# A change to a kernel

A Trainium2 kernel in raw Bass. Each change is traced through the code before it is run; then its result is given, and at the end why.

## The inputs

From the reference program:

~~~python
kernel_name = 'mk_gnn_resnorm_d4_gnn_r8_68a773'
~~~

The reference program's inputs, by name, type and shape:

~~~text
x: float32 [6250, 128]
src: int32 [106250]
dst: int32 [106250]
edge_type_8: int32 [106250]
edge_weight: float32 [106250]
L0_gnn_coef1: float32 [8, 4]
L0_gnn_bases1: float32 [4, 128, 128]
L0_gnn_loopw1: float32 [128, 128]
L0_gnn_bias1: float32 [128]
L0_gnn_coef2: float32 [8, 4]
L0_gnn_bases2: float32 [4, 128, 128]
L0_gnn_loopw2: float32 [128, 128]
L0_gnn_bias2: float32 [128]
L0_gnn_coef3: float32 [8, 4]
L0_gnn_bases3: float32 [4, 128, 128]
L0_gnn_loopw3: float32 [128, 128]
L0_gnn_bias3: float32 [128]
L1_gnn_W: float32 [128, 256]
L1_gnn_b: float32 [128]
L2_gnn_w1: float32 [8, 128, 128]
L2_gnn_sl1: float32 [128, 128]
L2_gnn_b1: float32 [128]
L2_gnn_w2: float32 [8, 128, 128]
L2_gnn_sl2: float32 [128, 128]
L2_gnn_b2: float32 [128]
L3_gnn_W: float32 [128, 256]
L3_gnn_b: float32 [128]
~~~

## The kernel

This version passes the check below. Parts that the changes do not touch are left out, as marked.

~~~python
import concourse.bass as bass
from concourse import mybir
from contextlib import ExitStack
F32 = mybir.dt.float32
BF16 = mybir.dt.bfloat16
I32 = mybir.dt.int32
ALU = mybir.AluOpType
ACT = mybir.ActivationFunctionType
AX = mybir.AxisListType
DVE = mybir.EngineType.DVE
SP = mybir.EngineType.SP
D = 128
N_NODES = 6250
N_EDGES = 106250
N_RELS = 8
N_BASES = 4
WIN = 16
KEYS = WIN * N_RELS
HALF = 8
RING = 2 * HALF
BLOCKS = 8
BLOCK = 104
TILES = BLOCKS * BLOCK
TURNS = TILES // RING
CHUNK = 512
SUB = CHUNK // D
CHUNKS = -(-N_NODES // CHUNK)
NP = CHUNKS * CHUNK
LAST = N_NODES - (CHUNKS - 1) * CHUNK
LAG = 4
PARTS = 3
MAX_PASSES = -(-N_NODES // WIN)
FAR = 100000.0
EPS = 1e-5
BUCKET = 64
BUCKETS = NP // BUCKET
PADS = N_EDGES // D
ROW = D + 2
GROUP = 4
GROUPS = TILES // GROUP
DEEP = 8
ROUNDS = GROUPS // DEEP
SPAN = 2 * BUCKET
TRASH = TILES * D
MAX_SWEEPS = BUCKETS
BLOCK_EDGES = HALF * D
BLOCKS_OF = NP // D
PAD_BUCKET = -(-N_NODES // BUCKET)
NATURAL = KEYS + WIN
THRESHOLDS = NATURAL + D
REL, MEAN = "relational", "mean"
LAYERS = [
    dict(kind=REL, src="x", lin=0, add=("x",), norm=False),
    dict(kind=REL, src="h", lin=1, add=("h",), norm=False),
    dict(kind=REL, src="h", lin=2, add=("h", "x"), norm=True),
    dict(kind=MEAN, mean=0, weighted=True, norm=True),
    dict(kind=REL, src="x", lin=3, add=(), norm=False),
    dict(kind=REL, src="h", lin=4, add=("x",), norm=True),
    dict(kind=MEAN, mean=1, weighted=False, norm=True),
]
REL_BEFORE = [sum(x["kind"] == REL for x in LAYERS[:n]) for n in range(len(LAYERS) + 1)]
MEAN_BEFORE = [sum(x["kind"] == MEAN for x in LAYERS[:n]) for n in range(len(LAYERS) + 1)]
NORM_BEFORE = [sum(x["norm"] for x in LAYERS[:n]) for n in range(len(LAYERS) + 1)]
NORMS = sum(x["norm"] for x in LAYERS)
KEPT_BEFORE = [sum(not x["norm"] for x in LAYERS[:n]) for n in range(len(LAYERS) + 1)]
def chunk_loop(eng, step):
    with eng.Fori(0, CHUNKS // 4) as i:
        for j in range(4):
            step(i * 4 + j, j, i)
    for c in range(CHUNKS // 4 * 4, CHUNKS):
        step(c, c % 4, c // 4)
def edge_passes(eng, P, more, before, turn, opened=None, moved=None):
    with eng.If(more > 0):
        with eng.Fori(0, more) as p:
            if opened:
                opened(p)
            with eng.Fori(0, TURNS) as i:
                turn(i, eng.snap(P * (before * TURNS) + p * TURNS + i))
            if moved:
                moved(p)
def edge_chunks(nc, eng, P, more, before, turn, round_end, step, last):
    def rounds(c):
        start = eng.value_load(round_end[0:1, bass.ds(c, 1)], min_val=0, max_val=TURNS)
        end = eng.value_load(round_end[0:1, bass.ds(c + 1, 1)], min_val=0, max_val=TURNS)
        with eng.If(start < end):
            with eng.Fori(0, end - start) as n:
                i = nc.s_assert_within(start + n, min_val=0, max_val=TURNS - 1,
                                       skip_runtime_bounds_check_because="rounds before end, which is TURNS at most")
                turn(i, eng.snap(P * (before * TURNS) + more * TURNS + i))
        return end
# ... lines 91 to 98 left out
def sum_sweeps(eng, left, turn, moved=None):
    with eng.If(left > 0):
        with eng.Fori(0, left) as p:
            with eng.Fori(0, ROUNDS) as i:
                turn(i, eng.snap(p * ROUNDS + i))
            if moved:
                moved(p)
# ... lines 106 to 118 left out
def is_chunk(c):
    return type(c) is not int or 0 <= c < CHUNKS
def cols(c):
    return bass.ds(c * CHUNK, CHUNK)
def build(nc, x, x_cols, src, src_cols, dst, etype, weight_cols, coefs, bases, loops, rel_ws, mean_ws, biases, mean_biases, out):
    with ExitStack() as ctx:
        def sb(name, shape, dt=F32):
            return ctx.enter_context(nc.sbuf_tensor(name, shape, dt))
        def bank(name):
            return ctx.enter_context(nc.psum_tensor(name, [128, 512], F32))
        def sem(name):
            return ctx.enter_context(nc.semaphore(name))
        tables = [nc.dram_tensor(f"h_table{n}", (NP, D), F32, kind="Internal").ap() for n in range(2)]
        sorted_rows = nc.dram_tensor("sorted_rows", (2 * TILES * D + 4 * D, ROW), F32, kind="Internal").ap()
        bucket_flat = nc.dram_tensor("bucket_flat", (TILES * D,), I32, kind="Internal").ap()
        off_flat = nc.dram_tensor("off_flat", (TILES * D,), I32, kind="Internal").ap()
# ... lines 135 to 137 left out
        nodes = {"x": xT, "h": hT}
        edges_i = sb("edges_i", [D, 3, BLOCKS * D], I32)
        dst_i, type_i = (edges_i[0:BLOCK, n, :].rearrange("p (c e) -> p c e", e=D) for n in range(2))
        srcT_i = edges_i[:, 2, 0:TILES + RING]
# ... lines 142 to 148 left out
        posT = sb("posT", [D, TILES])
        pos_i = sb("pos_i", [D, TILES], I32)
        first_window = sb("first_window", [1, TILES], I32)
        window = sb("window", [1, TILES], I32)
        passes = sb("passes", [1, 2], I32)
        round_end = sb("round_end", [1, CHUNKS + 1], I32)
        tile_i = sb("tile_i", [BLOCK, BLOCKS], I32)
        tile_round = sb("tile_round", [BLOCK, BLOCKS])
        chunk_end = sb("chunk_end", [BLOCK, CHUNKS])
        begun = sb("begun", [BLOCK, CHUNKS, BLOCKS])
        begun_last = sb("begun_last", [BLOCK, CHUNKS])
        chunk_round = sb("chunk_round", [CHUNKS, 1])
        span_row = sb("span_row", [1, 2])
        span_i = sb("span_i", [1, 2], I32)
        ident = sb("ident", [128, 128])
        ones = sb("ones", [128, 128])
        iota = sb("iota", [128, THRESHOLDS + BUCKETS])
        eps = sb("eps", [128, 1])
        lane = sb("lane", [128, 1])
        unused_i = sb("unused_i", [128, 4], I32)
        near_lane = sb("near_lane", [128, 1])
        edge_of = sb("edge_of", [128, GROUPS])
        zero = sb("zero", [128, 2 * BLOCKS_OF])
        basis = sb("basis", [D, 3, N_BASES, D])
# ... lines 173 to 184 left out
        ring = sb("ring", [D, DEEP * GROUP * ROW])
        rows_in = ring[:, 0:RING * D].rearrange("p (s d) -> p s d", d=D)
# ... lines 187 to 197 left out
        bucket_of = edges_i[0:BUCKETS, 0:2, 0:BLOCK_EDGES // 2]
        bucket_hot = ring[0:BUCKETS, RING * D:RING * D + BLOCK_EDGES]
        ranked = ring[0:BUCKETS, RING * D + BLOCK_EDGES:RING * D + 2 * BLOCK_EDGES]
        run = sb("run", [D, BLOCK_EDGES])
        before = run[:, 0:HALF * BUCKETS].rearrange("p (s b) -> p s b", b=BUCKETS)
# ... lines 203 to 235 left out
        SUM = [bank("sum0"), bank("sum1")]
        MSG = [bank("msg0"), bank("msg1")]
        LIN = [bank("lin0"), bank("lin1")]
        IOTA = bank("iota_ps")
        AGG = bank("agg")
        COUNTED = LIN[0]
        consts_set = sem("consts_set")
        src_in, dst_in, type_in, wgt_in = sem("src_in"), sem("dst_in"), sem("type_in"), sem("wgt_in")
        weights_in, late_weights_in = sem("weights_in"), sem("late_weights_in")
        dve_step = sem("dve_step")
        src_cast, key_set, low_set = sem("src_cast"), sem("key_set"), sem("low_set")
        turned_in = sem("turned_in")
        tables_set = sem("tables_set")
        row_read = sem("row_read")
        passes_set = sem("passes_set")
        gathered = [sem(f"gathered{s}") for s in range(RING)]
        onehot_ready = [sem(f"onehot_ready{q}") for q in range(4)]
        summed = [sem(f"summed{q}") for q in range(4)]
        evacuated = [sem(f"evacuated{q}") for q in range(4)]
        messaged = [sem(f"messaged{h}") for h in range(2)]
        added = sem("added")
        pass_moved = sem("pass_moved")
        waits_passed = sem("waits_passed")
        window_set = sem("window_set")
        win_in = [sem(f"win_in{q}") for q in range(4)]
        src_flat_in, flats_set, flats_out = sem("src_flat_in"), sem("flats_set"), sem("flats_out")
        bucket_in = [sem(f"bucket_in{h}") for h in range(2)]
        bucket_used = [sem(f"bucket_used{h}") for h in range(2)]
        rank_step, ranked_set, pos_summed, pos_kept = sem("rank_step"), sem("ranked_set"), sem("pos_summed"), sem("pos_kept")
        totals_set, totals_in = sem("totals_set"), sem("totals_in")
# ... lines 266 to 301 left out
        rows_dma = [sem(f"rows_dma{j}") for j in range(2)]
        back_turned, x_kept = sem("back_turned"), sem("x_kept")
        block = ctx.enter_context(nc.Block())
        X_LOADS = ((0, 3), (3, 6), (6, 9), (9, CHUNKS))
        def dma_before(l, j):
            return l * len(range(j, CHUNKS, 2))
        OPENED = 16
        GATHER_PASS = 16 * TURNS
        def count(P, p, layers_before, i):
            return P * (layers_before * TURNS) + p * TURNS + i
        def apart(eng):
            eng.sem_inc(waits_passed, 1)
        def store(eng, l, c, j):
            eng.wait_ge(rows_ready, c + (l * CHUNKS + 5))
            if l < len(LAYERS) - 1:
                eng.dma_start(tables[l % 2][cols(c), :].rearrange("(k p) d -> p k d", p=D),
                              rows[:, j, :, :]).then_inc(rows_dma[j], 16)
            elif type(c) is int and c == CHUNKS - 1:
                eng.dma_start(out[c * CHUNK:N_NODES, :], rows[0:LAST, j, 0, :]).then_inc(rows_dma[j], 16)
            else:
                eng.dma_start(out[cols(c), :].rearrange("(k p) d -> p k d", p=D),
                              rows[:, j, :, :]).then_inc(rows_dma[j], 16)
        @block.sync
        def _(sp):
            block_of = "(c p e) -> p c e"
            sp.dma_start(dst_i, dst.rearrange(block_of, p=BLOCK, e=D)).then_inc(dst_in, 16)
            sp.dma_start(srcT_i, src_cols).then_inc(src_in, 16)
            sp.dma_start(type_i, etype.rearrange(block_of, p=BLOCK, e=D)).then_inc(type_in, 16)
            for n, (c, c_end) in enumerate(X_LOADS):
                sp.dma_start(xT[:, c * CHUNK:c_end * CHUNK], x_cols[:, c * CHUNK:c_end * CHUNK]).then_inc(x_in[n], 16)
            sp.wait_ge(key_set, 1)
            sp.dma_start(bucket_i, src[0:TILES * D].rearrange(block_of, p=BLOCK, e=D)).then_inc(src_flat_in, 16)
            sp.wait_ge(flats_set, 2)
            sp.dma_start(off_flat.rearrange(block_of, p=BLOCK, e=D), off_i).then_inc(flats_out, 16)
            sp.dma_start(bucket_flat.rearrange(block_of, p=BLOCK, e=D), bucket_i).then_inc(flats_out, 16)
            sp.wait_ge(flats_out, 32)
            def load_flat(row, to, landed, h, first):
                sp.dma_start(to[:, h, :], row[bass.ds(first * D, to.shape[2])].partition_broadcast(to.shape[0]))\
                  .then_inc(landed[h], 16)
            with sp.Fori(0, 2 * TURNS) as n:
                for h in range(2):
                    sp.wait_ge(bucket_used[h], n + 1)
                    load_flat(bucket_flat, bucket_of, bucket_in, h, n * HALF + HALF // 2 * h)
            for h in range(2):
                sp.wait_ge(bucket_used[h], 2 * TURNS + 1)
            P = sp.value_load(passes[0:1, 0:1], min_val=1, max_val=MAX_PASSES)
            l = [x["kind"] for x in LAYERS].index(MEAN)
            for j in range(2):
                sp.wait_ge(rows_dma[j], 16 * dma_before(l, j) + 16)
            with sp.Fori(0, P) as p:
                sp.wait_ge(window_set, p + 1)
                apart(sp)
                with sp.Fori(0, TURNS) as i:
                    k = sp.snap(count(P, p, 0, i))
                    for h in range(2):
                        sp.wait_ge(near_ready[h], k + 1)
                        load_flat(off_flat, near_off, off_in, h, i * RING + HALF * h)
                        _, starts = nc.values_load_multi_w_load_instructions(
                            window[0:1, bass.ds(i * RING + HALF * h, HALF)], engines=[SP], min_val=0,
                            max_val=NP - WIN,
                            skip_runtime_bounds_check_because="starts are destinations, held to NP - WIN on the chip")
                        for s in range(HALF):
                            q = 2 * h + s // 4
                            if s % 4 == 0:
                                sp.wait_ge(expanded[q], k + 1)
                            sp.dma_start(win_rows[:, HALF * h + s, :],
                                         tables[(l - 1) % 2][bass.ds(starts[s], WIN), :]).then_inc(win_in[q], 16)
            sp.wait_ge(all_scattered, P + 1)
            apart(sp)
            sp.wait_ge(groups_set, 1)
            sweeps = sp.value_load(sweeps_i[0:1, 0:1], min_val=1, max_val=MAX_SWEEPS)
            with sp.Fori(0, sweeps) as p:
                n = sp.snap(p * GROUPS)
                for i in range(ROUNDS):
                    for g in range(DEEP):
                        G = DEEP * i + g
                        sp.wait_ge(grouped, n + (G + 1))
                        sp.dma_start(group_in[:, g, :, :].rearrange("p k c -> p (k c)"),
                                     sorted_rows[G * GROUP * D:(G + 1) * GROUP * D, :].rearrange("(p k) c -> p (k c)", k=GROUP))\
                          .then_inc(group_landed[g], 16)
            for j in range(2):
                sp.wait_ge(rows_dma[j], 16 * dma_before(len(LAYERS), j) + 16)
        @block.gpsimd
        def _(pool):
            nc.gpsimd.memset(ident[:, :], 0.0).then_inc(consts_set, 1)
            nc.gpsimd.memset(ones[:, :], 1.0).then_inc(consts_set, 1)
            nc.gpsimd.memset(eps[:, :], EPS).then_inc(consts_set, 1)
            nc.gpsimd.iota(iota[:, 0:KEYS].rearrange("p (r v) -> p r v", v=WIN), [[1, N_RELS], [N_RELS, WIN]],
                           base=0, channel_multiplier=0, allow_small_or_imprecise_dtypes=True).then_inc(consts_set, 1)
            nc.gpsimd.iota(iota[:, KEYS:KEYS + WIN], [[1, WIN]], base=0, channel_multiplier=0,
# ... lines 392 to 410 left out
            pool.wait_ge(src_in, 16)
            pool.wait_ge(passes_set, 1)
            P = pool.value_load(passes[0:1, 0:1], min_val=1, max_val=MAX_PASSES)
            more = pool.value_load(passes[0:1, 1:2], min_val=0, max_val=MAX_PASSES - 1)
            for l, layer in enumerate(LAYERS):
                r, m = REL_BEFORE[l], MEAN_BEFORE[l]
                if layer["kind"] == MEAN:
                    if m == 0:
# ... lines 419 to 421 left out
                        for q in range(4):
                            nc.gpsimd.indirect_dma_start(
                                out=sorted_rows, out_offset=bass.IndirectOffsetOnAxis(ap=unused_i[:, q:q + 1], axis=0),
                                in_=iota[:, 0:ROW], in_offset=None).then_inc(scattered[q], 16)
                        with pool.Fori(0, P) as p:
                            pool.wait_ge(place_set, p + 1)
                            apart(pool)
                            k = pool.snap(count(P, p, 0, 0))
                            for i in range(TURNS):
                                for q in range(4):
# ... lines 432 to 434 left out
                                    for s in range(4 * q, 4 * q + 4):
                                        t = RING * i + s
                                        nc.gpsimd.indirect_dma_start(
                                            out=sorted_rows, out_offset=bass.IndirectOffsetOnAxis(ap=pos_i[:, t:t + 1], axis=0),
                                            in_=scat[:, s, :], in_offset=None).then_inc(scattered[q], 16)
                            for q in range(4):
                                pool.wait_ge(scattered[q], p * (64 * TURNS) + (64 * TURNS + OPENED))
# ... lines 442 to 444 left out
                        with pool.Fori(0, sweeps) as p:
                            n = pool.snap(p * ROUNDS)
                            for i in range(ROUNDS):
                                for g in range(DEEP):
                                    G = DEEP * i + g
# ... lines 450 to 457 left out
                    for j in range(2):
                        pool.wait_ge(rows_dma[j], 16 * dma_before(l, j) + 16)
                    with pool.Fori(0, sweeps) as p:
                        n = pool.snap(sweeps * GROUPS + p * GROUPS)
                        for i in range(ROUNDS):
                            for g in range(DEEP):
                                G = DEEP * i + g
# ... lines 465 to 472 left out
                    continue
                rows_of = x if l == 0 else tables[(l - 1) % 2]
                if l:
                    for j in range(2):
                        pool.wait_ge(rows_dma[j], 16 * dma_before(l, j) + 16)
                with pool.Fori(0, P) as p:
                    pool.sem_inc(pass_opened, 1)
                    k = pool.snap(count(P, p, r, 0))
                    for i in range(TURNS):
                        for h in range(2):
                            pool.wait_ge(summed[2 * h + 1], k + (i + 1))
                            apart(pool)
                            for s in range(HALF * h, HALF * (h + 1)):
                                nc.gpsimd.indirect_dma_start(
                                    out=rows_in[:, s, :], out_offset=None, in_=rows_of[:, :],
                                    in_offset=bass.IndirectOffsetOnAxis(ap=srcT_i[:, i * RING + s:i * RING + s + 1], axis=0),
                                ).then_inc(gathered[s], 16)
                    with pool.If(p < more):
                        pool.wait_ge(summed[3], count(P, p, r, TURNS) + 1)
                        apart(pool)
                        for h in range(2):
                            pool.inc_swdge_sem(gathered[HALF * h:HALF * (h + 1)], [GATHER_PASS] * HALF, mode="sub")
        @block.scalar
        def _(act):
            act.sem_inc(evacuated[2], 1)
# ... lines 498 to 510 left out
            act.wait_ge(src_in, 16)
            act.activation(srcT[:, :], srcT_i, ACT.Copy).then_inc(src_cast, 1)
            for n, (tile, banks) in enumerate(((keyT, SUM), (offT, MSG))):
                for b in range(2):
# ... lines 515 to 525 left out
            def keep_x(stage, c, bank):
                act.wait_ge(back_turned, c + (stage * CHUNKS + 5))
                act.activation(xT[:, cols(c)], bank[:, :], ACT.Copy).then_inc(x_kept, 1)
            def start_acc(layer, c, j):
                act.wait_ge(acc_lin, c + (REL_BEFORE[LAYERS.index(layer)] * CHUNKS + 1))
                act.activation(acc[:, cols(c)], LIN[j % 2][:, :], ACT.Identity,
                               bias=bias[:, layer["lin"]:layer["lin"] + 1]).then_inc(acc_set, 1)
            act.wait_ge(passes_set, 1)
            act.wait_ge(round_ends_set, 1)
            P = act.value_load(passes[0:1, 0:1], min_val=1, max_val=MAX_PASSES)
            more = act.value_load(passes[0:1, 1:2], min_val=0, max_val=MAX_PASSES - 1)
            for l, layer in enumerate(LAYERS):
                rel = layer["kind"] == REL
                r = REL_BEFORE[l]
                if rel:
                    chunk_loop(act, lambda c, j, n: start_acc(layer, c, j))
                    def keep_pos(i):
                        act.wait_ge(pos_summed, i + (r * TURNS + 2))
                        act.activation(posT[:, bass.ds(i * HALF + r * (TURNS * HALF), HALF)], AGG[:, 0:HALF], ACT.Copy)\
                           .then_inc(pos_kept, 1)
                    def evacuate_ranking(i, k):
                        evacuate(i, k)
                        keep_pos(i)
                    def evacuate(i, k):
                        for h in range(2):
                            act.wait_ge(messaged[h], k + 1)
                            for q in (2 * h, 2 * h + 1):
                                act.wait_ge(summed[q], k + 1 + q % 2)
                                act.activation(
                                    sums[:, h, :, 4 * (q % 2):4 * (q % 2) + 4, :].rearrange("p r t v -> p t r v"),
                                    SUM[q % 2][:, :].rearrange("p (t r v) -> p t r v", t=4, v=WIN),
                                    ACT.Copy).then_inc(evacuated[q], 1)
                else:
                    m = MEAN_BEFORE[l]
                    def keep_own(c, n):
                        act.wait_ge(own_turned, n + (c + 1))
                        act.activation(hT[:, cols(c)], SUM[c % 2][:, :], ACT.Copy).then_inc(own_kept, 1)
                    def tags(k, i):
                        for q in range(4):
                            four = bass.ds(i * RING + 4 * q, 4)
                            act.wait_ge(scattered[q], k * 64 + OPENED)
                            act.activation(scat[:, 4 * q:4 * q + 4, D], srcT[:, four], ACT.Copy)
                            act.activation(scat[:, 4 * q:4 * q + 4, D + 1], dstT[:, four], ACT.Copy).then_inc(tagged[q], 1)
                    if m == 0:
                        act.wait_ge(lows_in, 2)
                        with act.Fori(0, P) as p:
                            for c in range(CHUNKS):
                                keep_own(c, p * CHUNKS)
                                with act.Fori(0, TURNS // CHUNKS) as u:
                                    i = u + TURNS // CHUNKS * c
                                    tags(act.snap(count(P, p, 0, i)), i)
                    else:
                        for c in range(CHUNKS):
                            keep_own(c, P * CHUNKS)
                def buffer_free(c, j, n):
                    act.wait_ge(rows_dma[j], n * 16 + (16 * dma_before(l, j) + 16))
                if not layer["norm"]:
                    def rows_out(c, j, n, end):
                        if is_chunk(c - 1):
                            act.wait_ge(turned, c + (l * CHUNKS + 2))
                            buffer_free(c - 1, 1 - j, n if j else n - 1)
                            act.activation(rows[:, 1 - j, :, :].rearrange("p k d -> p (k d)"), LIN[1 - j][:, :],
                                           ACT.Copy).then_inc(rows_ready, 1)
                        if is_chunk(c - 2):
                            store(act, l, c - 2, j)
# ... lines 591 to 595 left out
                def deviate(c, j):
                    act.wait_ge(var_ready, c + (n_norm * CHUNKS + 1))
                    act.activation(std[:, j, :], mv[:, j, :, 1], ACT.Sqrt, bias=eps[:, 0:1]).then_inc(std_ready, 1)
                def norm_step(c, j, n, end):
                    if is_chunk(c - 2):
                        deviate(c - 2, j)
                    if is_chunk(c - 3):
                        store(act, l, c - 3, 1 - j)
                        if not last_layer:
                            keep_x(n_norm, c - 3, AGG)
# ... lines 606 to 612 left out
        def _(pe):
# ... lines 614 to 626 left out
            def turn_table(tile, banks):
                for b in range(2):
                    for c in range(4):
                        last = nc.tensor.transpose(banks[b][:, c * BLOCK:(c + 1) * BLOCK], tile[:, 4 * b + c, :],
                                                   ident[0:BLOCK, 0:BLOCK])
                    last.then_inc(turned_in, 1)
# ... lines 633 to 640 left out
            turn_table(type_f, SUM)
            pe.wait_ge(passes_set, 1)
            turn_table(dst_f, MSG)
            pe.wait_ge(weights_in, 16 * 4)
            nc.tensor.matmul(AGG[:, 0:3 * N_RELS * N_BASES], ones[0:1, :], coef_row[:, :],
                             start=True, stop=True).then_inc(turned_in, 1)
            def back(layer, c, j):
                n = NORM_BEFORE[LAYERS.index(layer)]
                pe.wait_ge(rows_ready, c + (LAYERS.index(layer) * CHUNKS + 5))
                pe.wait_ge(x_kept, c + (n * CHUNKS + 2))
                for s in range(SUB):
                    last = nc.tensor.transpose(AGG[:, s * D:(s + 1) * D], rows[:, j, s, :], ident[:, :])
                last.then_inc(back_turned, 1)
            def own(layer, c, j):
                r = REL_BEFORE[LAYERS.index(layer)]
                pe.wait_ge(acc_set, c + (r * CHUNKS + 1))
                nc.tensor.matmul(LIN[j % 2][:, :], loop_w[:, layer["lin"], :],
                                 nodes[layer["src"]][:, cols(c)], start=True, stop=True).then_inc(acc_lin, 1)
            pe.wait_ge(round_ends_found, 1)
            pe.wait_ge(tables_set, 5)
# ... lines 661 to 666 left out
            P = pe.value_load(passes[0:1, 0:1], min_val=1, max_val=MAX_PASSES)
            more = pe.value_load(passes[0:1, 1:2], min_val=0, max_val=MAX_PASSES - 1)
            for l, layer in enumerate(LAYERS):
                rel = layer["kind"] == REL
                r = REL_BEFORE[l]
                if rel:
# ... lines 673 to 690 left out
                    if layer["lin"] < 3:
                        W = mix_w
                        pe.wait_ge(part, layer["lin"] + 1)
                    else:
                        W = rel_w[:, layer["lin"] - 3, :, :]
# ... lines 696 to 702 left out
                    def opened(p):
                        pe.wait_ge(pass_opened, P * r + p + 1)
                        apart(pe)
                    def sum_pos(i):
                        pe.wait_ge(ranked_set, i + (r * TURNS + 1))
                        pe.wait_ge(pos_kept, i + (r * TURNS + 1))
                        for t in range(HALF):
                            last = nc.tensor.matmul(AGG[:, t:t + 1], ranked[:, t * D:(t + 1) * D], ones[0:BUCKETS, 0:1],
                                                    start=True, stop=True)
                        last.then_inc(pos_summed, 1)
                    def messages_ranking(i, k):
                        messages(i, k)
                        sum_pos(i)
                    def messages(i, k):
                        for h in range(2):
                            for q in (2 * h, 2 * h + 1):
                                pe.wait_ge(onehot_ready[q], k + 1)
                                pe.wait_ge(evacuated[(q + 2) % 4], k + 1)
                                for t in range(4):
                                    pe.wait_ge(gathered[4 * q + t], i * 16 + (GATHER_PASS * r + 16))
                                    last = nc.tensor.matmul(SUM[q % 2][:, t * KEYS:(t + 1) * KEYS], rows_in[:, 4 * q + t, :],
                                                            onehot[:, 4 * q + t, :], start=True, stop=True)
                                last.then_inc(summed[q], 1)
                            for q in (2 * h, 2 * h + 1):
                                pe.wait_ge(evacuated[q], k + 1 + h)
                            pe.wait_ge(added, k * RING + HALF * h + HALF)
                            for n in range(N_RELS):
                                last = nc.tensor.matmul(MSG[h][:, 0:HALF * WIN], W[:, n, :],
                                                        sums[:, h, n, :, :].rearrange("p t v -> p (t v)"),
                                                        start=(n == 0), stop=(n == N_RELS - 1))
                            last.then_inc(messaged[h], 1)
                else:
                    pe.wait_ge(x_kept, 2 + CHUNKS * NORM_BEFORE[l])
                    m = MEAN_BEFORE[l]
                    def own_rows(c, n):
                        pe.wait_ge(own_kept, n + (c + 1))
                        apart(pe)
                        rows_of = SUM[c % 2]
                        nc.tensor.matmul(rows_of[:, :].rearrange("p (s d) -> p s d", d=D), ones_bf[:, :],
                                         bias_parts[:, m * D:(m + 1) * D].unsqueeze(1).broadcast_to([PARTS, SUB, D]),
                                         start=True, stop=False)
                        for s in range(SUB):
                            at = c * CHUNK + s * D
                            last = nc.tensor.matmul(rows_of[:, s * D:(s + 1) * D], xT[:, at:at + D], mean_wT[:, m, 0, :],
                                                    start=False, stop=(s == SUB - 1))
                        last.then_inc(own_turned, 1)
# ... lines 749 to 806 left out
                def mix_sums(c, j):
                    pe.wait_ge(agg_ready, m * CHUNKS + c + 1)
                    pe.wait_ge(rows_ready, c + (l * CHUNKS + 3))
                    for s in range(SUB):
                        at = c * CHUNK + s * D
                        last = nc.tensor.matmul(LIN[j][:, s * D:(s + 1) * D], acc[:, at:at + D], mean_wT[:, m, 1, :],
                                                start=True, stop=True)
                    last.then_inc(turned, 1)
                def turn(c, j):
                    pe.wait_ge(y_ready, c + (r * CHUNKS + 1))
                    pe.wait_ge(rows_ready, c + (l * CHUNKS + 3))
                    for s in range(SUB):
                        last = nc.tensor.transpose(LIN[j][:, s * D:(s + 1) * D], y[:, j, s * D:(s + 1) * D], ident[:, :])
                    last.then_inc(turned, 1)
                def rel_step(c, j, n, end):
                    if is_chunk(c - 1):
                        turn(c - 1, 1 - j)
                    if layer["norm"] and is_chunk(c - 3):
                        back(layer, c - 3, 1 - j)
                def mean_step(c, j, end):
                    if is_chunk(c - 1):
                        mix_sums(c - 1, 1 - j)
                    if l < len(LAYERS) - 1 and is_chunk(c - 3):
                        back(layer, c - 3, 1 - j)
# ... lines 831 to 839 left out
        def _(dve):
            steps_done = [0]
            def link(ins):
                steps_done[0] += 1
                ins.then_inc(dve_step, 1)
                dve.wait_ge(dve_step, steps_done[0])
# ... lines 846 to 876 left out
            nc.vector.tensor_scalar(passes[:, :], span_i[:, :], WIN.bit_length() - 1, None,
                                    ALU.logical_shift_right).then_inc(passes_set, 1)
            dve.wait_ge(type_in, 16)
            link(nc.vector.tensor_copy(type_f[:, :, :], type_i[:, :, :]))
# ... lines 881 to 895 left out
            dve.wait_ge(round_ends_set, 1)
            dve.wait_ge(passes_set, 1)
            dve.wait_ge(row_read, 1)
            dve.wait_ge(src_cast, 1)
            dve.wait_ge(lanes_set, 5)
            P = dve.value_load(passes[0:1, 0:1], min_val=1, max_val=MAX_PASSES)
            more = dve.value_load(passes[0:1, 1:2], min_val=0, max_val=MAX_PASSES - 1)
            for l, layer in enumerate(LAYERS):
# ... lines 904 to 971 left out
                def onehots(h, i, k):
                    dve.wait_ge(summed[2 * h + 1], k + 1)
                    each = [D, 4, KEYS]
                    for q in (2 * h, 2 * h + 1):
                        nc.vector.tensor_tensor(onehot[:, 4 * q:4 * q + 4, :], IOTA[:, 0:KEYS].unsqueeze(1).broadcast_to(each),
                                                keyT[:, bass.ds(i * RING + 4 * q, 4)].unsqueeze(2).broadcast_to(each),
                                                ALU.is_equal).then_inc(onehot_ready[q], 1)
                def adds(h, i, k):
                    _, starts = nc.values_load_multi_w_load_instructions(
                        window[0:1, bass.ds(i * RING + HALF * h, HALF)], engines=[DVE], min_val=0, max_val=NP - WIN,
                        skip_runtime_bounds_check_because="starts are destinations, held to NP - WIN on the chip")
                    dve.wait_ge(messaged[h], k + 2)
                    for s in range(HALF):
                        dve.wait_ge(added, k * RING + (RING + HALF * h + s))
                        at = bass.ds(starts[s], WIN)
                        nc.vector.tensor_tensor(acc[:, at], MSG[h][:, s * WIN:(s + 1) * WIN], acc[:, at],
                                                ALU.add).then_inc(added, 1)
# ... lines 989 to 1006 left out
                def rank(i):
                    n = dve.snap(i + r * TURNS)
                    half = BLOCK_EDGES // 2
                    for h in range(2):
                        dve.wait_ge(bucket_in[h], n * 16 + 16)
                        nc.vector.tensor_scalar(bucket_hot[:, h * half:(h + 1) * half], bucket_of[:, h, :], lane[0:BUCKETS, 0:1],
                                                None, ALU.is_equal).then_inc(bucket_used[h], 1)
                    for h in range(2):
                        dve.wait_ge(bucket_used[h], n + 2)
                        dve.wait_ge(rank_step, n * 2 + (h + 1))
                        hot = bucket_hot[:, h * half:(h + 1) * half]
# ... lines 1018 to 1026 left out
                def settle(i):
                    each = [D, HALF, BUCKETS]
                    for h in range(2):
# ... lines 1030 to 1039 left out
                        nc.vector.scalar_tensor_tensor(posT[:, at], starts_of[:, HALF * h:HALF * (h + 1)], -1.0, posT[:, at],
                                                       ALU.add, ALU.add).then_inc(settle_step, 1)
                def sources():
                    for c in range(BLOCKS):
                        ins = nc.vector.tensor_scalar(since[0:BLOCK, c * BLOCK:(c + 1) * BLOCK], ident[0:BLOCK, 0:BLOCK],
# ... lines 1045 to 1070 left out
                def nears(h, k):
                    dve.wait_ge(off_in[h], k * 16 + 16)
                    dve.wait_ge(expanded[2 * h + 1], k + 1)
                    nc.vector.tensor_scalar(nearT[:, h, :], near_off[:, h, :], near_lane[0:WIN, 0:1], None,
                                            ALU.is_equal).then_inc(near_ready[h], 1)
# ... lines 1076 to 1091 left out
                def scales(h, i, k):
                    for q in (2 * h, 2 * h + 1):
                        dve.wait_ge(expanded[q], k + 2)
                        dve.wait_ge(scattered[q], k * 64 + OPENED)
                        nc.vector.tensor_tensor(scat[:, 4 * q:4 * q + 4, 0:D], MSG[q % 2][:, :].rearrange("p (t d) -> p t d", d=D),
                                                wgtT[:, bass.ds(i * RING + 4 * q, 4)].unsqueeze(2).broadcast_to([D, 4, D]),
                                                ALU.mult).then_inc(scaled[q], 1)
# ... lines 1099 to 1119 left out
                def sweep_end(p, m):
                    nc.vector.tensor_scalar(groups_at[:, :], groups_at[:, :], float(SPAN), float(NP - SPAN),
                                            ALU.add, ALU.min).then_inc(sweep_moved, 1)
                    nc.vector.tensor_scalar(IOTA[:, NATURAL:NATURAL + D], IOTA[:, NATURAL:NATURAL + D], float(SPAN), None,
                                            ALU.add).then_inc(sweep_moved, 1)
                    dve.wait_ge(sweep_moved, left * (2 * m) + p * 2 + 2)
                    apart(dve)
                if rel:
                    def opened(p):
                        onehots(0, 0, dve.snap(count(P, p, r, 0)))
                        dve.wait_ge(acc_set, 2 + CHUNKS * (r + 1))
                    def turn(i, k):
                        onehots(1, i, k)
                        adds(0, i, k)
                        with dve.If(i < TURNS - 1):
                            onehots(0, nc.s_assert_within(i + 1, min_val=1, max_val=TURNS - 1,
                                                          skip_runtime_bounds_check_because="the condition above"), k + 1)
                        adds(1, i, k)
                    def moved(p):
                        nc.vector.tensor_scalar(window[:, :], window[:, :], float(WIN), float(NP - WIN),
                                                ALU.add, ALU.min).then_inc(pass_moved, 1)
                        nc.vector.tensor_scalar(IOTA[:, 0:KEYS], IOTA[:, 0:KEYS], float(KEYS), None, ALU.add)\
                          .then_inc(pass_moved, 1)
                        dve.wait_ge(pass_moved, more * (2 * r) + p * 2 + 2)
                        apart(dve)
                else:
                    m = MEAN_BEFORE[l]
                    if m == 0:
# ... lines 1148 to 1157 left out
                        for j in range(2):
                            dve.wait_ge(rows_dma[j], 16 * dma_before(l, j) + 16)
                        with dve.Fori(0, P) as p:
                            dve.wait_ge(all_scattered, p + 1)
# ... lines 1162 to 1175 left out
                            dve.wait_ge(place_step, p * 6 + 6)
                            dve.wait_ge(expanded[3], count(P, p, 0, TURNS - 1) + 2)
                            nc.vector.tensor_scalar(window[:, :], window[:, :], float(WIN), float(NP - WIN),
                                                    ALU.add, ALU.min).then_inc(window_set, 1)
# ... lines 1180 to 1202 left out
                def columns(c, j, end):
                    dve.wait_ge(added, P * (r * TILES) + more * TILES + end * RING + RING)
                    dve.wait_ge(turned, c + (l * CHUNKS + 1))
                    if not layer["norm"] and not (type(c) is int and c < 2):
# ... lines 1207 to 1218 left out
                def keep(c, j):
                    dve.wait_ge(y_ready, c + (r * CHUNKS + 1))
                    apart(dve)
                    nc.vector.tensor_copy(hT[:, cols(c)], y[:, j, :]).then_inc(y_kept, 1)
                def moments(c, j):
                    dve.wait_ge(turned, c + (l * CHUNKS + 3))
                    for s in range(SUB):
                        ins = nc.vector.bn_stats(stats[:, j, s, :], LIN[j][:, s * D:(s + 1) * D])
                    ins.then_inc(stats_done, 1)
                def variances(c, j):
                    dve.wait_ge(stats_done, c + (n_norm * CHUNKS + 1))
                    apart(dve)
                    for s in range(SUB):
                        ins = nc.vector.bn_aggr(mv[:, j, s, :], stats[:, j, s, :])
                    ins.then_inc(var_ready, 1)
                def normalise(c, j, n):
                    dve.wait_ge(std_ready, c + (n_norm * CHUNKS + 1))
                    nc.vector.reciprocal(rstd[:, j, :], std[:, j, :]).then_inc(rstd_done, 1)
                    dve.wait_ge(rows_dma[j], n * 16 + (16 * dma_before(l, j) + 16))
                    dve.wait_ge(back_turned, n_norm * CHUNKS + 4 if l == len(LAYERS) - 1 else c + (n_norm * CHUNKS + 3))
                    dve.wait_ge(rstd_done, c + (n_norm * CHUNKS + 1))
                    for s in range(SUB):
                        new = (LIN[j] if rel else y[:, j, :])[:, s * D:(s + 1) * D]
                        ins = nc.vector.tensor_scalar(rows[:, j, s, :], new, mv[:, j, s, 0:1],
                                                      rstd[:, j, s:s + 1], ALU.subtract, ALU.mult)
                    ins.then_inc(rows_ready, 1)
                def rel_step(c, j, n, end):
                    if is_chunk(c):
                        columns(c, j, end)
                    if not layer["norm"]:
                        if is_chunk(c - 1):
                            keep(c - 1, 1 - j)
                        return
                    if is_chunk(c - 1):
                        moments(c - 1, 1 - j)
                        variances(c - 1, 1 - j)
                    if is_chunk(c - 2):
                        normalise(c - 2, j, n - 1)
                def mean_step(c, j, end):
                    if is_chunk(c):
                        dve.wait_ge(group_added, sweeps * (m * GROUPS) + left * GROUPS + end * DEEP + DEEP)
                        dve.sem_inc(agg_ready, 1)
                    if is_chunk(c - 1):
                        combine(c - 1, 1 - j)
                        variances(c - 1, 1 - j)
                    if is_chunk(c - 2):
                        normalise(c - 2, j, (c - 2) // 2)
                if rel:
                    def turn_ranking(i, k):
                        onehots(1, i, k)
                        rank(i)
                        adds(0, i, k)
                        with dve.If(i < TURNS - 1):
                            onehots(0, nc.s_assert_within(i + 1, min_val=1, max_val=TURNS - 1,
                                                          skip_runtime_bounds_check_because="the condition above"), k + 1)
                        adds(1, i, k)
                    def turn_settling(i, k):
                        turn(i, k)
                        settle(i)
# ... lines 1278 to 1286 left out
def kernel(x, src, dst, edge_type_8, edge_weight,
# ... lines 1288 to 1297 left out
    def padded(edges, value):
        return _np.concatenate([edges, _np.full(TILES * D - N_EDGES, value, edges.dtype)])
    def by_tile(edges):
        return edges.reshape(-1, D).T
    sources = padded(_np.asarray(src), 0)
    sources = _np.concatenate([sources, sources[0:RING * D]])
# ... lines 1304 to 1321 left out
    operands = [nc.dram_tensor(name, array.shape, _mybir.dt.from_np(array.dtype), kind="ExternalInput").ap()
                for name, array in arrays.items()]
    out = nc.dram_tensor("out_0_dram", (N_NODES, D), _mybir.dt.float32, kind="ExternalOutput").ap()
# ... lines 1325 to 1328 left out
~~~

## The check

Each version is built for the chip and then run in the instruction-level simulator with its race detector on. The run must end, and the outputs must be finite and agree with the reference within bounds. A version can fail by a data race, a semaphore race, a deadlock, NaN or inf, wrong values, a read of memory that it has not written, or a refusal by the build. The simulator fills memory that was never written with NaN and refuses most reads of bytes that still belong to an earlier tile.

## Change 1, to the kernel above

~~~diff
--- before.py
+++ after.py
@@ -18,6 +18,7 @@
 KEYS = WIN * N_RELS
 HALF = 8
 RING = 2 * HALF
+LENT = 16
 BLOCKS = 8
 BLOCK = 104
 TILES = BLOCKS * BLOCK
@@ -160,6 +161,7 @@
         chunk_round = sb("chunk_round", [CHUNKS, 1])
         span_row = sb("span_row", [1, 2])
         span_i = sb("span_i", [1, 2], I32)
+        lent_i = sb("lent_i", [1, 2, LENT], I32)
         ident = sb("ident", [128, 128])
         ones = sb("ones", [128, 128])
         iota = sb("iota", [128, THRESHOLDS + BUCKETS])
@@ -249,6 +251,8 @@
         row_read = sem("row_read")
         passes_set = sem("passes_set")
         gathered = [sem(f"gathered{s}") for s in range(RING)]
+        lent_in = [sem(f"lent_in{h}") for h in range(2)]
+        lent_landed = [sem(f"lent_landed{h}") for h in range(2)]
         onehot_ready = [sem(f"onehot_ready{q}") for q in range(4)]
         summed = [sem(f"summed{q}") for q in range(4)]
         evacuated = [sem(f"evacuated{q}") for q in range(4)]
@@ -329,6 +333,46 @@
             sp.dma_start(type_i, etype.rearrange(block_of, p=BLOCK, e=D)).then_inc(type_in, 16)
             for n, (c, c_end) in enumerate(X_LOADS):
                 sp.dma_start(xT[:, c * CHUNK:c_end * CHUNK], x_cols[:, c * CHUNK:c_end * CHUNK]).then_inc(x_in[n], 16)
+            sp.wait_ge(passes_set, 1)
+            P = sp.value_load(passes[0:1, 0:1], min_val=1, max_val=MAX_PASSES)
+            more = sp.value_load(passes[0:1, 1:2], min_val=0, max_val=MAX_PASSES - 1)
+            def lent_sources(h, i):
+                sp.dma_start(lent_i[:, h, :], src[bass.ds((i * RING + (HALF * h + HALF - 1)) * D + (D - LENT), LENT)]
+                             .rearrange("(o e) -> o e", o=1)).then_inc(lent_in[h], 16)
+            def lent_opened():
+                for h in range(2):
+                    lent_sources(h, 0)
+            def lent_rows(l, i, p):
+                r = REL_BEFORE[l]
+                k = sp.snap(count(P, p, r, i))
+                for h in range(2):
+                    sp.wait_ge(lent_in[h], k * 16 + P * (16 * r) + p * 16 + 16)
+                    sp.wait_ge(summed[2 * h + 1], k + 1)
+                    for part_of in range(0, LENT, 8):
+                        _, sources = nc.values_load_multi_w_load_instructions(
+                            lent_i[0:1, h, part_of:part_of + 8], engines=[SP], min_val=0, max_val=N_NODES - 1,
+                            skip_runtime_bounds_check_because="sources are numbers of nodes")
+                        for e in range(8):
+                            sp.dma_start(rows_in[D - LENT + part_of + e:D - LENT + part_of + e + 1, HALF * h + HALF - 1, :],
+                                         (x if l == 0 else tables[(l - 1) % 2])[bass.ds(sources[e], 1), :]).then_inc(lent_landed[h], 16)
+                    lent_sources(h, i + 1)
+            def lent_passes(l):
+                with sp.If(more > 0):
+                    with sp.Fori(0, more) as p:
+                        lent_opened()
+                        with sp.Fori(0, TURNS) as i:
+                            lent_rows(l, i, p)
+            def lent_turns(l):
+                if l:
+                    for j in range(2):
+                        sp.wait_ge(rows_dma[j], 16 * dma_before(l, j) + 16)
+                lent_passes(l)
+                lent_opened()
+                with sp.Fori(0, TURNS) as i:
+                    lent_rows(l, i, more)
+            lent_passes(0)
+            lent_opened()
+            lent_rows(0, 0, more)
             sp.wait_ge(key_set, 1)
             sp.dma_start(bucket_i, src[0:TILES * D].rearrange(block_of, p=BLOCK, e=D)).then_inc(src_flat_in, 16)
             sp.wait_ge(flats_set, 2)
@@ -338,14 +382,25 @@
             def load_flat(row, to, landed, h, first):
                 sp.dma_start(to[:, h, :], row[bass.ds(first * D, to.shape[2])].partition_broadcast(to.shape[0]))\
                   .then_inc(landed[h], 16)
-            with sp.Fori(0, 2 * TURNS) as n:
-                for h in range(2):
-                    sp.wait_ge(bucket_used[h], n + 1)
-                    load_flat(bucket_flat, bucket_of, bucket_in, h, n * HALF + HALF // 2 * h)
+            for l in range(2):
+                if l:
+                    for j in range(2):
+                        sp.wait_ge(rows_dma[j], 16 * dma_before(l, j) + 16)
+                    lent_passes(l)
+                    lent_opened()
+                    lent_rows(l, 0, more)
+                with sp.Fori(0, TURNS) as i:
+                    n = sp.snap(i + l * TURNS)
+                    for h in range(2):
+                        sp.wait_ge(bucket_used[h], n + 1)
+                        load_flat(bucket_flat, bucket_of, bucket_in, h, n * HALF + HALF // 2 * h)
+                    with sp.If(i < TURNS - 1):
+                        lent_rows(l, nc.s_assert_within(i + 1, min_val=1, max_val=TURNS - 1,
+                                                        skip_runtime_bounds_check_because="the condition above"), more)
             for h in range(2):
                 sp.wait_ge(bucket_used[h], 2 * TURNS + 1)
-            P = sp.value_load(passes[0:1, 0:1], min_val=1, max_val=MAX_PASSES)
-            l = [x["kind"] for x in LAYERS].index(MEAN)
+            lent_turns(2)
+            l = MEAN_BEFORE.index(1) - 1
             for j in range(2):
                 sp.wait_ge(rows_dma[j], 16 * dma_before(l, j) + 16)
             with sp.Fori(0, P) as p:
@@ -379,6 +434,8 @@
                         sp.dma_start(group_in[:, g, :, :].rearrange("p k c -> p (k c)"),
                                      sorted_rows[G * GROUP * D:(G + 1) * GROUP * D, :].rearrange("(p k) c -> p (k c)", k=GROUP))\
                           .then_inc(group_landed[g], 16)
+            lent_turns(4)
+            lent_turns(5)
             for j in range(2):
                 sp.wait_ge(rows_dma[j], 16 * dma_before(len(LAYERS), j) + 16)
         @block.gpsimd
@@ -483,9 +540,10 @@
                             pool.wait_ge(summed[2 * h + 1], k + (i + 1))
                             apart(pool)
                             for s in range(HALF * h, HALF * (h + 1)):
+                                held_by = D - LENT if s % HALF == HALF - 1 else D
                                 nc.gpsimd.indirect_dma_start(
-                                    out=rows_in[:, s, :], out_offset=None, in_=rows_of[:, :],
-                                    in_offset=bass.IndirectOffsetOnAxis(ap=srcT_i[:, i * RING + s:i * RING + s + 1], axis=0),
+                                    out=rows_in[0:held_by, s, :], out_offset=None, in_=rows_of[:, :],
+                                    in_offset=bass.IndirectOffsetOnAxis(ap=srcT_i[0:held_by, i * RING + s:i * RING + s + 1], axis=0),
                                 ).then_inc(gathered[s], 16)
                     with pool.If(p < more):
                         pool.wait_ge(summed[3], count(P, p, r, TURNS) + 1)
@@ -720,6 +778,8 @@
                                 pe.wait_ge(evacuated[(q + 2) % 4], k + 1)
                                 for t in range(4):
                                     pe.wait_ge(gathered[4 * q + t], i * 16 + (GATHER_PASS * r + 16))
+                                    if 4 * q + t in (HALF - 1, RING - 1):
+                                        pe.wait_ge(lent_landed[h], k * (16 * LENT) + 16 * LENT)
                                     last = nc.tensor.matmul(SUM[q % 2][:, t * KEYS:(t + 1) * KEYS], rows_in[:, 4 * q + t, :],
                                                             onehot[:, 4 * q + t, :], start=True, stop=True)
                                 last.then_inc(summed[q], 1)
~~~

### Trace

1. The diff, hunk by hunk.
 - `LENT = 16` is a new constant.
 - `lent_i` is a new SBUF tile `[1, 2, 16]` I32, 128 bytes per partition.
 - `lent_in[0..1]` and `lent_landed[0..1]` are four new semaphores.
 - SP start: waits `passes_set`, loads `P` and `more`, defines the lent helpers, then runs `lent_passes(0)`, `lent_opened()` and `lent_rows(0, 0, more)`.
 - SP bucket loop: split into layers 0 and 1, with `lent_rows` for the next turn inside each trip.
 - SP before the mean layer: `lent_turns(2)`, and `l = MEAN_BEFORE.index(1) - 1`.
 - SP end: `lent_turns(4)` and `lent_turns(5)`.
 - Pool: gathers of slots 7 and 15 shrink to partitions 0:112.
 - PE: waits `lent_landed[h]` before the matmuls on slots 7 and 15.

2. Constants. TILES = 832, RING = 16, TURNS = 52. `MEAN_BEFORE` is [0,0,0,0,1,1,1,2], so `index(1) - 1` is 3, the same layer as the removed `index(MEAN)`. The relational layers are 0, 1, 2, 4 and 5, and all five get lent rows.

3. Are the right node numbers fetched? For turn i and half h the tile is 16i + 8h + 7, and the slice starts at tile*128 + 112 and takes 16. These are edges 112 to 127 of that tile, exactly the partitions that the pool drops with `held_by = D - LENT`. The largest call is `lent_sources(1, 52)`: tile 847, elements 108528 to 108543. `sources` is padded to 832*128 and then extended by `sources[0:RING*D]`, giving 848*128 = 108544 elements. The array shape fits exactly, provided the left-out part of `kernel` passes it as `src`; `src[0:TILES * D]` shows that a longer array is expected.

4. Are the row writes safe against PE? `lent_rows` waits `summed[2 * h + 1]` at `k + 1`, the same value that the pool awaits before gathering. Slot 7 is read by q = 1 and slot 15 by q = 3, so for k ≥ 1 the awaited increment follows the last read of the old rows. The initial increment of `summed[1]` and `summed[3]` is in lines left out; the pool relied on it already. Partitions 112:128 and 0:112 are disjoint, so the pool's gather and SP's rows do not overlap.

5. Does PE wait for all of them? Each half-turn issues 16 DMAs of 16, so 256. PE awaits `k * 256 + 256`. At k = 0 that is 256, at k = 1 it is 512, at k = 51 it is 13312. Turn k+1 cannot add early, because its DMAs follow `summed[2h+1] >= k + 2`, which comes after PE's wait in turn k. This closes. With P = 1 the final value over five layers is 260*256 = 66560; the Trainium skill does not say how large a semaphore may grow, so nothing is rested on it.

6. Can SP hang between bucket loads and lent rows? Trip i of layer 0 awaits `bucket_used[h] >= i + 1`, loads the bucket data for turn i, then `lent_rows(i + 1)` awaits `summed[1]` and `summed[3]` at i + 2 (with `more` = 0). Those need PE's turn i, whose lent rows were issued on the previous trip and whose `onehots(1, i, k)` stands before `rank(i)` on DVE. `rank(i)` needs `bucket_in`, already issued. No cycle shows; the body of `rank` is partly left out. At layer 1, SP awaits `rows_dma` at `16 * dma_before(1, j) + 16`; the stores are issued by the scalar engine and need nothing that SP issues after this wait. `passes_set` at the start depends on `dst`, whose load SP has already issued. The printed order gives no deadlock.

7. Tables. `lent_rows` reads `tables[(l - 1) % 2]` or `x`, as `rows_of` does, and `lent_turns` awaits both `rows_dma` semaphores before reading. For layer 4 it comes after the `group_in` loop, and that wait means layer 3 has been stored. This is ordered.

8. Counts of `lent_in`. Per pass each half gets one load from `lent_opened` and 52 from `lent_sources(h, i + 1)`, hence 53. Before turn i of pass p there have been (P*r + p)*53 + i + 1 loads. The awaited value is k*16 + P*16*r + p*16 + 16 with k = (P*r + p)*52 + i, which is the same number. With P = 1: layer 0 turn 0 awaits 16, turn 1 awaits 32, turn 51 awaits 832; layer 1 turn 0 awaits 864 = 54*16. Since 54 loads have been issued by then, the wait is met only when all have landed.

9. Are the writes of `lent_i` ordered among themselves? Turn i awaits load i before it reads the numbers into registers, and only afterwards issues load i + 1. The registers feed the row DMAs issued first, so the reads precede the overwrite. Within a pass each pair of loads is separated by a wait on `lent_in[h]`.

10. The pass boundary differs. In turn 51, `lent_sources(h, i + 1)` still runs, with i + 1 = 52, as load 53. For layer 0 it is issued on trip i = 50 of the bucket loop, through `lent_rows(l, 51, more)`. SP next awaits `bucket_used` at 52, loads buckets, awaits the two `rows_dma` semaphores, and runs `lent_opened()`, whose `lent_sources(h, 0)` writes `lent_i[:, h, :]` again as load 54. The last wait on `lent_in[h]` was 832, which covers load 52 only. Nobody else waits on `lent_in`, and no reader consumes load 53. So is load 54 ordered after load 53 by anything?

11. The `rows_dma` waits prove layer 0's stores finished; they carry nothing from load 53's own completion. Both loads are on the SP queue, but the Trainium skill's DMA page states that two DMAs through the same engine are not ordered in their writes, and that the completion semaphore is the ordering an author has. The wait at 864 arrives after both are in flight: it tells that both landed, not in which order. Two DMA writes to the same 64 bytes are therefore unordered.

12. Would values suffer? The wrapped sources equal `sources[0:RING*D]`, so loads 53 and 54 carry the same numbers. Outputs stay right, and the fault is the unordered overlap itself. It recurs before layers 2, 4 and 5, and between passes if `more` > 0. The final load 53 of layer 5 has no follower.

13. Weighing. Row data, counts, bounds and SP's progress hold on the printed lines. The certain defect is the write after write on `lent_i`, met first at the turn from layer 0 to layer 1 even with one pass. The race detector should report a data race between the `lent_sources(h, 52)` load and the next `lent_opened` load. The remaining doubt is whether the detector treats DMAs of one queue as ordered; in that case the version would probably pass.

Verdict before the run: it fails with a data race (chance of passing: 27 in 100).

### Result

The version failed with a data race.

~~~text
RaceCondition: Single-core race (core 0)
WRITE(lent_i) without proper synchronization with prior op WRITE(lent_i) that updates lent_in1 to 3392, but this WRITE only waited on lent_in1 >= 3376. Both are SDMA packets (numbered per (queue, engine) ring, over the whole run, in the order their producers registered them): prior is packets on HWDGE queue of SP (qSPDynamicHW) engines 0 (#8441 on engine 0); current is packets on HWDGE queue of SP (qSPDynamicHW) engines 0 (#8443 on engine 0): same ring (engine 0), but no packet from #8441 up to (not including) #8443 carries DMB or WB, and a bit on the later packet itself orders nothing before  [cut]
Prior Instruction I-3942 :  SP DMACopy out=[dt.int32@lent_i_set+16:[[32, 1], [1, 16]], R64[SP_bcreg0_lo:SP_bcreg0_hi]] in=[dt.int32@in_src_dram_set:R[SP_tmp_3940][[16, 1], [1, 16]], R64[SP_bcreg0_lo:SP_bcreg0_hi]] queue=qSPDynamicHW mode=Copy oob_is_err=True cce_op=AluOpType.bypass single_packet=False ant_dge_precooked=True  update:S[lent_in1]+=16
Current Instruction I-4244 :  SP DMACopy out=[dt.int32@lent_i_set+16:[[32, 1], [1, 16]]] in=[dt.int32@in_src_dram_set+2032:[[16, 1], [1, 16]]] queue=qSPDynamicHW mode=Copy oob_is_err=True cce_op=AluOpType.bypass single_packet=False ant_dge_precooked=True  update:S[lent_in1]+=16
~~~

## Trying a fix

Steps 10 and 11 found this fault. The prior write raises `lent_in1` to 3392 = 212 * 16, load 4 * 53, likely layer 4's surplus; the current one opens layer 5, having waited only for 3376. A repair must await every surplus load; one wait in `lent_rows` covers all boundaries.

~~~diff
--- before.py
+++ after.py
@@ -357,4 +357,5 @@
                                          (x if l == 0 else tables[(l - 1) % 2])[bass.ds(sources[e], 1), :]).then_inc(lent_landed[h], 16)
                     lent_sources(h, i + 1)
+                    sp.wait_ge(lent_in[h], k * 16 + P * (16 * r) + p * 16 + 32)
             def lent_passes(l):
                 with sp.If(more > 0):
~~~

Turn i has issued i + 2 loads of its pass, so the new wait counts exactly the load just issued: 53 * 16 per pass at turn 51. Every overwrite by `lent_opened` or the next turn then follows a landed load. The load depends on nothing after it, so no deadlock arises. The open risk is a later fault in layer 5, where `lent_landed` reaches 66560; this leaves some doubt. Chance of passing: 84 in 100.

The patched version passed the check.

The run confirms that the new wait closes the reported write order; it was not run on a chip. In `lent_rows` it cures the closings, but adds more order than needed: inside a pass the wait at the top of the next turn already covered each load. It gives up the overlap of that load with the other half's rows and the next bucket loads. The try's "A repair must await every surplus load" asks too much: with `P` = 1 the surplus loads of layers 0, 1 and 2 are covered by later awaited DMAs, as shown below. The feared count of 66560 in `lent_landed` raised no failure; that `P` is 1 stays likely. The new wait as reached through `lent_passes` is not proven, since that branch likely never ran.

## Why change 1 failed

The deciding rule is in the message, and the Trainium skill's page "DMA: Bandwidth & Descriptors" agrees: one ring does not order two DMA writes; the first one's full semaphore count does. Before the change no such buffer existed: gathers took `srcT_i`, loaded once behind `src_in`.

On the printed padding, tiles 832 to 847 repeat tiles 0 to 15, so a chip would likely get right values; it is the checker that objects.

The trace in hindsight. Step 10 decided it, with the rule that step 11 names: an unread load 53 and a reopening that does not wait for it.

Step 13, "met first at the turn from layer 0 to layer 1", is false: the count of 212 loads places the report, with `P` = 1, at layer 4 to layer 5.

Step 11, "they carry nothing from load 53's own completion", is false for layer 0. Trip 51's later bucket load increments `bucket_in`, which `rank` awaits before `adds`, and the stores follow. By the DMA page that strongly ordered increment lands after earlier writes of its engine. That the checker credits this chain is likely. Step 12's "It recurs before layers 2, 4 and 5" is false for 2 and 4 on the same ground: layer 1's trip 51 also ends with a bucket load that `rank` awaits, and before layer 4 come layer 3's `off_in` loads, which `nears` awaits.

Step 13's queue doubt is settled by "same ring". The counts in steps 2, 3, 5 and 8 recompute, and the patched version's pass agrees with them. Step 6 leaned on the left-out part of `rank`, step 3 on `kernel`.

To carry over. When a prefetch loop issues one load beyond its last consumer, check that its full semaphore count, or that of a later DMA of the same queue whose increments follow it on the same engines, is awaited before the loop is reopened on the same buffer; for the first place reported, follow which later awaited DMAs of that queue on that engine already cover it.
